# Attention stage: software pipelining across half-units, with the negation of the maxima and the sum copy moved from the scalar engine to the vector engine

A Trainium2 kernel in raw Bass, reviewed for correctness before it was run.

## The reference

~~~python
import numpy as np
import jax
import jax.numpy as jnp
def _softmax(x, axis=-1):
    return jax.nn.softmax(x, axis=axis)
def _gelu(x):
    return jax.nn.gelu(x, approximate=True)
def _silu(x):
    return jax.nn.silu(x)
def _sigmoid(x):
    return jax.nn.sigmoid(x)
def _layernorm(x, axis=-1, eps=1e-05):
    m = jnp.mean(x, axis=axis, keepdims=True)
    v = jnp.var(x, axis=axis, keepdims=True)
    return (x - m) / jnp.sqrt(v + eps)
def _scatter_add(tgt, idx, src, axis=0):
    return tgt.at[idx].add(src)
def _segment_sum(src, seg, n):
    return jax.ops.segment_sum(src, seg, n)
kernel_name = 'mk_macaron_d2_jaxref_r8_b50540'
def setup_inputs(seed: int=0):
    np.random.seed(seed)
    _w = jnp.asarray
    def _L0_attn_setup():
        import jax, jax.numpy as jnp
        import numpy as np
        D_MODEL = 128
        N_HEAD = 16
        N_KV_HEAD = 4
        HEAD_DIM = D_MODEL // N_HEAD
        N_GROUP = N_HEAD // N_KV_HEAD
        ROPE_BASE = 10000.0
        ROPE_DIM = HEAD_DIM
        def _rope_tables(seq_len, dtype):
            half = ROPE_DIM // 2
            inv_freq = 1.0 / ROPE_BASE ** (jnp.arange(0, half, dtype=jnp.float32) * 2.0 / ROPE_DIM)
            pos = jnp.arange(seq_len, dtype=jnp.float32)
            freqs = pos[:, None] * inv_freq[None, :]
            return (jnp.cos(freqs).astype(dtype), jnp.sin(freqs).astype(dtype))
        def _apply_rope(t):
            S = t.shape[2]
            cos, sin = _rope_tables(S, t.dtype)
            half = ROPE_DIM // 2
            t1 = t[..., :half]
            t2 = t[..., half:ROPE_DIM]
            rot = jnp.concatenate([t1 * cos - t2 * sin, t1 * sin + t2 * cos], axis=-1)
            if ROPE_DIM < t.shape[-1]:
                rot = jnp.concatenate([rot, t[..., ROPE_DIM:]], axis=-1)
            return rot
        key = jax.random.key(seed)
        ks = jax.random.split(key, 5)
        B, S = (1, 512)
        sd = 1.0 / np.sqrt(D_MODEL)
        x = jax.random.normal(ks[0], (B, S, D_MODEL), dtype=jnp.float32)
        w_q = jax.random.normal(ks[1], (D_MODEL, N_HEAD * HEAD_DIM), dtype=jnp.float32) * sd
        w_k = jax.random.normal(ks[2], (D_MODEL, N_KV_HEAD * HEAD_DIM), dtype=jnp.float32) * sd
        w_v = jax.random.normal(ks[3], (D_MODEL, N_KV_HEAD * HEAD_DIM), dtype=jnp.float32) * sd
        w_o = jax.random.normal(ks[4], (D_MODEL, D_MODEL), dtype=jnp.float32) * sd
        return {'x': x, 'w_q': w_q, 'w_k': w_k, 'w_v': w_v, 'w_o': w_o}
    _L0_attn_in = _L0_attn_setup()
    def _L0_ffn_setup():
        import jax, jax.numpy as jnp
        import numpy as np
        DIM = 128
        def _reference_tuple_inner(x, W_r, W_k, W_v, mu_r, mu_k):
            B, T, C = x.shape
            x_prev = jnp.concatenate([jnp.zeros((B, 1, C), x.dtype), x[:, :-1, :]], axis=1)
            xr = mu_r * x + (1.0 - mu_r) * x_prev
            xk = mu_k * x + (1.0 - mu_k) * x_prev
            r = jax.nn.sigmoid(jnp.einsum('btc,dc->btd', xr, W_r))
            k = jnp.einsum('btc,dc->btd', xk, W_k)
            k_act = jnp.square(jax.nn.relu(k))
            out = r * jnp.einsum('btc,dc->btd', k_act, W_v)
            new_state = x[:, -1, :]
            return (out, new_state)
        key = jax.random.key(seed)
        ks = jax.random.split(key, 6)
        B, T, C = (8, 256, DIM)
        x = jax.random.normal(ks[0], (B, T, C), dtype=jnp.float32)
        s = 1.0 / np.sqrt(C)
        W_r = jax.random.uniform(ks[1], (C, C), jnp.float32, -s, s)
        W_k = jax.random.uniform(ks[2], (C, C), jnp.float32, -s, s)
        W_v = jax.random.uniform(ks[3], (C, C), jnp.float32, -s, s)
        mu_r = jax.random.uniform(ks[4], (C,), jnp.float32)
        mu_k = jax.random.uniform(ks[5], (C,), jnp.float32)
        return {'x': x, 'W_r': W_r, 'W_k': W_k, 'W_v': W_v, 'mu_r': mu_r, 'mu_k': mu_k}
    _L0_ffn_in = _L0_ffn_setup()
    def _L1_attn_setup():
        import jax, jax.numpy as jnp
        import numpy as np
        key = jax.random.key(seed)
        ks = jax.random.split(key, 5)
        Bsz, T, d = (8, 256, 128)
        x = jax.random.normal(ks[0], (Bsz, T, d), dtype=jnp.float32)
        W_in = jax.random.normal(ks[1], (d, d), dtype=jnp.float32) * (1.0 / np.sqrt(d))
        b_in = jnp.zeros((d,), dtype=jnp.float32)
        log_A = -jnp.ones((d,), dtype=jnp.float32)
        B_vec = jax.random.normal(ks[2], (d,), dtype=jnp.float32) * 0.05
        C = jax.random.normal(ks[3], (d, d), dtype=jnp.float32) * 0.05
        D = jnp.zeros((d,), dtype=jnp.float32)
        return {'x': x, 'W_in': W_in, 'b_in': b_in, 'log_A': log_A, 'B_vec': B_vec, 'C': C, 'D': D}
    _L1_attn_in = _L1_attn_setup()
    def _L1_ffn_setup():
        import jax, jax.numpy as jnp
        import numpy as np
        TOP_K = 2
        def _ffn(x, gw, uw, dw):
            return jax.nn.silu(x @ gw.T) * (x @ uw.T) @ dw.T
        key = jax.random.key(seed)
        ks = jax.random.split(key, 8)
        w = lambda k, shape: jax.random.normal(k, shape, jnp.float32) * 0.02
        return dict(x=jax.random.normal(ks[0], (4, 256, 128), jnp.float32), gate_w=w(ks[1], (8, 128)), expert_gate=w(ks[2], (8, 352, 128)), expert_up=w(ks[3], (8, 352, 128)), expert_down=w(ks[4], (8, 128, 352)), shared_gate=w(ks[5], (352, 128)), shared_up=w(ks[6], (352, 128)), shared_down=w(ks[7], (128, 352)))
    _L1_ffn_in = _L1_ffn_setup()
    _d = {'L0_attn_x': _L0_attn_in['x'], 'L0_attn_w_q': _L0_attn_in['w_q'], 'L0_attn_w_k': _L0_attn_in['w_k'], 'L0_attn_w_v': _L0_attn_in['w_v'], 'L0_attn_w_o': _L0_attn_in['w_o'], 'L0_ffn_W_r': _L0_ffn_in['W_r'], 'L0_ffn_W_k': _L0_ffn_in['W_k'], 'L0_ffn_W_v': _L0_ffn_in['W_v'], 'L0_ffn_mu_r': _L0_ffn_in['mu_r'], 'L0_ffn_mu_k': _L0_ffn_in['mu_k'], 'L1_attn_W_in': _L1_attn_in['W_in'], 'L1_attn_b_in': _L1_attn_in['b_in'], 'L1_attn_log_A': _L1_attn_in['log_A'], 'L1_attn_B_vec': _L1_attn_in['B_vec'], 'L1_attn_C': _L1_attn_in['C'], 'L1_attn_D': _L1_attn_in['D'], 'L1_ffn_gate_w': _L1_ffn_in['gate_w'], 'L1_ffn_expert_gate': _L1_ffn_in['expert_gate'], 'L1_ffn_expert_up': _L1_ffn_in['expert_up'], 'L1_ffn_expert_down': _L1_ffn_in['expert_down'], 'L1_ffn_shared_gate': _L1_ffn_in['shared_gate'], 'L1_ffn_shared_up': _L1_ffn_in['shared_up'], 'L1_ffn_shared_down': _L1_ffn_in['shared_down']}
    _x0 = _d['L0_attn_x']
    _d['L0_attn_x'] = jax.random.normal(jax.random.fold_in(jax.random.key(seed), 1), (4, 1024, 128), dtype=_x0.dtype)
    del _x0
    return _d
def reference(L0_attn_x, L0_attn_w_q, L0_attn_w_k, L0_attn_w_v, L0_attn_w_o, L0_ffn_W_r, L0_ffn_W_k, L0_ffn_W_v, L0_ffn_mu_r, L0_ffn_mu_k, L1_attn_W_in, L1_attn_b_in, L1_attn_log_A, L1_attn_B_vec, L1_attn_C, L1_attn_D, L1_ffn_gate_w, L1_ffn_expert_gate, L1_ffn_expert_up, L1_ffn_expert_down, L1_ffn_shared_gate, L1_ffn_shared_up, L1_ffn_shared_down):
    def _L0_attn_ref(x, w_q, w_k, w_v, w_o):
        import jax, jax.numpy as jnp
        import numpy as np
        D_MODEL = 128
        N_HEAD = 16
        N_KV_HEAD = 4
        HEAD_DIM = D_MODEL // N_HEAD
        N_GROUP = N_HEAD // N_KV_HEAD
        ROPE_BASE = 10000.0
        ROPE_DIM = HEAD_DIM
        def _rope_tables(seq_len, dtype):
            half = ROPE_DIM // 2
            inv_freq = 1.0 / ROPE_BASE ** (jnp.arange(0, half, dtype=jnp.float32) * 2.0 / ROPE_DIM)
            pos = jnp.arange(seq_len, dtype=jnp.float32)
            freqs = pos[:, None] * inv_freq[None, :]
            return (jnp.cos(freqs).astype(dtype), jnp.sin(freqs).astype(dtype))
        def _apply_rope(t):
            S = t.shape[2]
            cos, sin = _rope_tables(S, t.dtype)
            half = ROPE_DIM // 2
            t1 = t[..., :half]
            t2 = t[..., half:ROPE_DIM]
            rot = jnp.concatenate([t1 * cos - t2 * sin, t1 * sin + t2 * cos], axis=-1)
            if ROPE_DIM < t.shape[-1]:
                rot = jnp.concatenate([rot, t[..., ROPE_DIM:]], axis=-1)
            return rot
        B, S, _ = x.shape
        q = (x @ w_q).reshape(B, S, N_HEAD, HEAD_DIM).transpose(0, 2, 1, 3)
        k = (x @ w_k).reshape(B, S, N_KV_HEAD, HEAD_DIM).transpose(0, 2, 1, 3)
        v = (x @ w_v).reshape(B, S, N_KV_HEAD, HEAD_DIM).transpose(0, 2, 1, 3)
        q = _apply_rope(q)
        k = _apply_rope(k)
        k = jnp.repeat(k, N_GROUP, axis=1)
        v = jnp.repeat(v, N_GROUP, axis=1)
        scale = 1.0 / jnp.sqrt(jnp.asarray(HEAD_DIM, dtype=x.dtype))
        scores = jnp.einsum('bhqd,bhkd->bhqk', q, k) * scale
        attn = jax.nn.softmax(scores, axis=-1)
        out = jnp.einsum('bhqk,bhkd->bhqd', attn, v)
        out = out.transpose(0, 2, 1, 3).reshape(B, S, D_MODEL)
        return out @ w_o
    def _L0_ffn_ref(x, W_r, W_k, W_v, mu_r, mu_k):
        import jax, jax.numpy as jnp
        import numpy as np
        DIM = 128
        def _reference_tuple_inner(x, W_r, W_k, W_v, mu_r, mu_k):
            B, T, C = x.shape
            x_prev = jnp.concatenate([jnp.zeros((B, 1, C), x.dtype), x[:, :-1, :]], axis=1)
            xr = mu_r * x + (1.0 - mu_r) * x_prev
            xk = mu_k * x + (1.0 - mu_k) * x_prev
            r = jax.nn.sigmoid(jnp.einsum('btc,dc->btd', xr, W_r))
            k = jnp.einsum('btc,dc->btd', xk, W_k)
            k_act = jnp.square(jax.nn.relu(k))
            out = r * jnp.einsum('btc,dc->btd', k_act, W_v)
            new_state = x[:, -1, :]
            return (out, new_state)
        return _reference_tuple_inner(x, W_r, W_k, W_v, mu_r, mu_k)[0]
    def _L1_attn_ref(x, W_in, b_in, log_A, B_vec, C, D):
        import jax, jax.numpy as jnp
        import numpy as np
        u = jnp.einsum('btd,de->bte', x, W_in) + b_in
        A = -jnp.exp(log_A)
        b = u * B_vec
        a = jnp.broadcast_to(A, b.shape)
        def combine(e1, e2):
            a1, b1 = e1
            a2, b2 = e2
            return (a1 * a2, b1 * a2 + b2)
        _, h_seq = jax.lax.associative_scan(combine, (a, b), axis=1)
        y = jnp.einsum('bts,sd->btd', h_seq, C)
        return y + x * D
    def _L1_ffn_ref(x, gate_w, expert_gate, expert_up, expert_down, shared_gate, shared_up, shared_down):
        import jax, jax.numpy as jnp
        import numpy as np
        TOP_K = 2
        def _ffn(x, gw, uw, dw):
            return jax.nn.silu(x @ gw.T) * (x @ uw.T) @ dw.T
        B, S, H = x.shape
        xf = x.reshape(-1, H)
        T = xf.shape[0]
        E = expert_gate.shape[0]
        shared = _ffn(xf, shared_gate, shared_up, shared_down)
        logits = xf @ gate_w.T
        probs = jax.nn.softmax(logits, axis=-1)
        topw, topi = jax.lax.top_k(probs, TOP_K)
        topw = topw / (topw.sum(-1, keepdims=True) + 1e-20)
        comb = jnp.zeros((T, E), xf.dtype).at[jnp.arange(T)[:, None], topi].add(topw)
        def body(acc, ws):
            gw, uw, dw, wcol = ws
            return (acc + _ffn(xf, gw, uw, dw) * wcol[:, None], None)
        routed, _ = jax.lax.scan(body, jnp.zeros_like(xf), (expert_gate, expert_up, expert_down, comb.T))
        return (shared + routed).reshape(B, S, H)
    x = L0_attn_x
    x = x + 0.5 * _L0_ffn_ref(_layernorm(x, axis=-1), L0_ffn_W_r, L0_ffn_W_k, L0_ffn_W_v, L0_ffn_mu_r, L0_ffn_mu_k)
    x = x + _L0_attn_ref(_layernorm(x, axis=-1), L0_attn_w_q, L0_attn_w_k, L0_attn_w_v, L0_attn_w_o)
    x = x + 0.5 * _L0_ffn_ref(_layernorm(x, axis=-1), L0_ffn_W_r, L0_ffn_W_k, L0_ffn_W_v, L0_ffn_mu_r, L0_ffn_mu_k)
    x = x + 0.5 * _L1_ffn_ref(_layernorm(x, axis=-1), L1_ffn_gate_w, L1_ffn_expert_gate, L1_ffn_expert_up, L1_ffn_expert_down, L1_ffn_shared_gate, L1_ffn_shared_up, L1_ffn_shared_down)
    x = x + _L1_attn_ref(_layernorm(x, axis=-1), L1_attn_W_in, L1_attn_b_in, L1_attn_log_A, L1_attn_B_vec, L1_attn_C, L1_attn_D)
    x = x + 0.5 * _L1_ffn_ref(_layernorm(x, axis=-1), L1_ffn_gate_w, L1_ffn_expert_gate, L1_ffn_expert_up, L1_ffn_expert_down, L1_ffn_shared_gate, L1_ffn_shared_up, L1_ffn_shared_down)
    return x
_drawn_inputs = setup_inputs
def setup_inputs(seed=0):
    import zlib
    import numpy as np
    out = dict(_drawn_inputs(seed))
    spreads = {'L1_attn_b_in': (0.0, 2.0), 'L1_attn_log_A': (-1.0, 0.6), 'L1_attn_D': (0.0, 0.1)}
    factors = {'L0_ffn_W_r': 3.146,
     'L0_ffn_mu_r': 6.183,
     'L1_ffn_gate_w': 8.0,
     'L1_ffn_expert_gate': 8.0,
     'L1_ffn_expert_up': 8.0,
     'L1_ffn_expert_down': 8.0,
     'L1_ffn_shared_gate': 5.918,
     'L1_ffn_shared_up': 5.873,
     'L1_ffn_shared_down': 5.898}
    for name, (base, spread) in spreads.items():
        noise = np.random.default_rng([zlib.crc32(name.encode()), seed]).standard_normal(out[name].shape)
        drawn = base * np.exp(spread * noise) if base else spread * noise
        out[name] = jnp.asarray(drawn.astype(out[name].dtype))
    for name, factor in factors.items():
        out[name] = (out[name] * factor).astype(out[name].dtype)
    return out
~~~

## The kernel before

This version passed the check below.

Parts that the change does not touch are left out, as marked.

~~~python
from contextlib import ExitStack
import numpy as np
import concourse.bass as bass
from concourse import mybir
F32 = mybir.dt.float32
BF16 = mybir.dt.bfloat16
ALU = mybir.AluOpType
ACT = mybir.ActivationFunctionType
AX = mybir.AxisListType
ds = bass.ds
P = 128
D = 128
B, T = 4, 1024
NT = B * T // P
TB = T // P
CH = 512
TC = CH // P
EPS = 1e-5
class Core:
    def __init__(self, nc, ctx):
        self.nc, self.ctx = nc, ctx
        self.stage = ""
    def sb(self, name, shape, dt=F32, ctx=None):
        return (ctx or self.ctx).enter_context(self.nc.sbuf_tensor(self.stage + name, shape, dt))
    def ps(self, name, shape, ctx, dt=F32):
        return ctx.enter_context(self.nc.psum_tensor(self.stage + name, shape, dt))
    def sem(self, name):
        return self.ctx.enter_context(self.nc.semaphore(self.stage + name))
# ... lines 29 to 35 left out
class Link:
    def __init__(self, eng, sem, base=0):
        self.eng, self.sem, self.base, self.n = eng, sem, base, 0
    def __call__(self, ins):
        ins.then_inc(self.sem, 1)
        self.n += 1
        self.eng.wait_ge(self.sem, self.base + self.n)
def sum_up(k, dve, written, count, passed, first, n):
    dve.wait_ge(written, count)
# ... lines 45 to 109 left out
def token_mix_stage(k, w):
# ... lines 111 to 116 left out
    with ExitStack() as ctx:
# ... lines 118 to 135 left out
        def _(dve):
# ... lines 137 to 139 left out
            with dve.Fori(0, B) as i:
                link = Link(dve, dve_link, i * links)
                for c in range(2):
                    dve.wait_ge(turned, nth(i * 2 + c))
                    normalise(k, dve, xn[c], i * TB + c * TC, TC).then_inc(xn_ready, 1)
                for c in range(2):
# ... lines 146 to 152 left out
                    dve.scalar_tensor_tensor(xk[c][:, :], diff[:, :], w["mu_k"][:, 0:1], xt[:, c * CH:(c + 1) * CH],
                                             ALU.mult, ALU.add).then_inc(mixed, 1)
                for c in range(2):
                    chunk = k.x[:, ds(i * TB + c * TC, TC), :]
                    dve.wait_ge(tanh_done, nth(i * 2 + c + 1))
                    dve.wait_ge(value_ready, nth(i * 2 + c + 1))
                    dve.scalar_tensor_tensor(prod[c][:, :, :], tanh[c][:, :, :], 1.0, value_ps[c][:, :, :],
                                             ALU.add, ALU.mult).then_inc(product_done, 1)
                    dve.wait_ge(product_done, nth(i * 2 + c + 1))
                    dve.scalar_tensor_tensor(chunk, prod[c][:, :, :], 0.25, chunk, ALU.mult, ALU.add).then_inc(added, 1)
                    sum_up(k, dve, added, nth(i * 2 + c + 1), passed, i * TB + c * TC, TC)
                assert link.n == links, link.n
        @block.tensor
        def _(pe):
            with pe.Fori(0, B) as i:
                for c in range(2):
                    pe.wait_ge(xn_ready, nth(i * 2 + c + 1))
                    pe.wait_ge(xt_ready, nth(i * 2 + c))
                    turn(k, pe, turn_ps[c], xn[c], TC).then_inc(turned, 1)
                for c in range(2):
                    pe.wait_ge(mixed, nth(i * 2 + c + 1))
# ... lines 174 to 188 left out
        def _(act):
            with act.Fori(0, B) as i:
                for c in range(2):
                    act.wait_ge(turned, nth(i * 2 + c + 1))
                    act.wait_ge(mixed, nth(i * 2))
                    act.activation(xt[:, 1 + c * CH:1 + (c + 1) * CH], turn_ps[c][:, :], ACT.Copy).then_inc(xt_ready, 1)
                for c in range(2):
                    act.wait_ge(key_ready, nth(i * 2 + c + 1))
# ... lines 197 to 201 left out
                    act.wait_ge(product_done, nth(i * 2 + c))
                    act.activation(tanh[c][:, :, :], gate_ps[c][:, :, :], ACT.Tanh, scale=0.5).then_inc(tanh_done, 1)
H, HKV, HD = 16, 4, 8
G = H // HKV
U = B * HKV
SCALE = float(1.0 / np.sqrt(np.float32(HD)))
PARTS = 3
SPLIT = PARTS * PARTS * HD
AUG = SPLIT + 2
VW = 32
KT = T // P
def rope_tables():
# ... lines 214 to 217 left out
    return np.tile(np.concatenate([cos, cos]), (H, 1)), np.tile(np.concatenate([-sin, sin]), (H, 1))
def after(eng, sem, n):
    if not isinstance(n, int) or n > 0:
        eng.wait_ge(sem, nth(n))
def project_stage(k, w, qd, kd):
    nc = k.nc
    names = ("xn_ready turned xt_ready q_ready q_rotated q_split1 q_rest q_split2 q_split3 k_ready k_rotated "
             "k_split1 k_rest k_split2 k_split3 v_ready v_copied v_filled tables_in")
    s, dve_link = k.sems(names), k.sem("dve_link")
# ... lines 227 to 229 left out
    with ExitStack() as ctx:
# ... lines 231 to 245 left out
        def _(sp):
            start(sp, [*s.values(), *q_out, k_out])
            for dst, src in ((cos[:, :], tables[0]), (sin[:, :], tables[1]),
                             (cos_k[0:32, :], tables[0, 0:32, 0:CH]), (cos_k[32:64, :], tables[0, 0:32, CH:T]),
                             (sin_k[0:32, :], tables[1, 0:32, 0:CH]), (sin_k[32:64, :], tables[1, 0:32, CH:T])):
                sp.dma_start(dst, src).then_inc(s["tables_in"], 16)
            with sp.Fori(0, B) as i:
                for c in range(2):
                    sp.wait_ge(s["q_split3"], nth(i * 2 + c + 1))
# ... lines 255 to 267 left out
        def _(pool):
            pool.memset(k.values[:, :, :, :], 0.0).then_inc(s["v_filled"], 1)
            pool.wait_ge(s["v_filled"], nth(1))
            pool.memset(k.values[:, :, :, HD:HD + 1], 1.0).then_inc(s["v_filled"], 1)
            pool.wait_ge(s["v_filled"], nth(2))
        @block.vector
        def _(dve):
            dve.wait_ge(s["tables_in"], nth(16 * 6))
            with dve.Fori(0, B) as i:
                link = Link(dve, dve_link, i * 3)
                for c in range(2):
                    dve.wait_ge(s["turned"], nth(i * 2 + c))
                    normalise(k, dve, xn[c], i * TB + c * TC, TC).then_inc(s["xn_ready"], 1)
                for c in range(2):
                    dve.wait_ge(s["q_ready"], nth(i * 2 + c + 1))
                    dve.wait_ge(s["q_split3"], nth(i * 2 + c))
                    dve.tensor_tensor(turn_cos[:, :], q_ps[c][:, :], cos[:, c * CH:(c + 1) * CH], ALU.mult)
                    link(dve.tensor_tensor(turn_sin[:, :], qs_ps[c][:, :], sin[:, c * CH:(c + 1) * CH], ALU.mult))
                    dve.tensor_tensor(rot[:, :], turn_cos[:, :], turn_sin[:, :], ALU.add).then_inc(s["q_rotated"], 1)
                    dve.wait_ge(s["q_split1"], nth(i * 2 + c + 1))
# ... lines 288 to 292 left out
                dve.wait_ge(s["k_split3"], nth(i))
                dve.tensor_tensor(kcos[:, :], key_ps[:, :], cos_k[:, :], ALU.mult)
                link(dve.tensor_tensor(ksin[:, :], keys_ps[:, :], sin_k[:, :], ALU.mult))
                dve.tensor_tensor(krot[:, :], kcos[:, :], ksin[:, :], ALU.add).then_inc(s["k_rotated"], 1)
                dve.wait_ge(s["k_split1"], nth(i + 1))
# ... lines 298 to 301 left out
        def _(pe):
            with pe.Fori(0, B) as i:
                for c in range(2):
                    pe.wait_ge(s["xn_ready"], nth(i * 2 + c + 1))
                    pe.wait_ge(s["xt_ready"], nth(i * 2 + c))
                    turn(k, pe, turn_ps, xn[c], TC).then_inc(s["turned"], 1)
                for c in range(2):
                    pe.wait_ge(s["xt_ready"], nth(i * 2 + c + 1))
# ... lines 310 to 325 left out
        def _(act):
            act.wait_ge(s["v_filled"], nth(2))
            with act.Fori(0, B) as i:
                for c in range(2):
                    act.wait_ge(s["turned"], nth(i * 2 + c + 1))
                    act.wait_ge(s["v_ready"], nth(i))
                    act.activation(xt[c][:, :], turn_ps[:, :], ACT.Copy).then_inc(s["xt_ready"], 1)
                for c in range(2):
                    act.wait_ge(s["q_rotated"], nth(i * 2 + c + 1))
                    act.wait_ge(q_out[c], nth(i * (16 * HKV)))
                    act.activation(q_parts[c][:, 0, :], rot[:, :], ACT.Copy).then_inc(s["q_split1"], 1)
                    act.wait_ge(s["q_rest"], nth(i * 2 + c + 1))
                    act.activation(q_parts[c][:, 1, :], turn_cos[:, :], ACT.Copy).then_inc(s["q_split2"], 1)
                act.wait_ge(s["k_rotated"], nth(i + 1))
                act.wait_ge(k_out, nth(i * (16 * 2 * HKV)))
                act.activation(k_parts[:, 0, :], krot[:, :], ACT.Copy).then_inc(s["k_split1"], 1)
                act.wait_ge(s["k_rest"], nth(i + 1))
                act.activation(k_parts[:, 1, :], kcos[:, :], ACT.Copy).then_inc(s["k_split2"], 1)
                act.wait_ge(s["v_ready"], nth(i + 1))
                for g in range(HKV):
                    last = act.activation(k.values[:, ds(i * HKV + g, 1), :, 0:HD].rearrange("p a t d -> p (a t) d"),
                                          v_ps[:, :, g * HD:(g + 1) * HD], ACT.Copy)
                last.then_inc(s["v_copied"], 1)
def attention_stage(k, qd, kd):
    nc = k.nc
    s = k.sems("s1_full s1_max st_full exp_done pv_done o_copied o_turned o_scaled m_turned m_copied m_split "
               "v_ready den_ready ones_set")
    q1_in, q2_in, m_in = ([k.sem(f"{n}{j}") for j in range(2)] for n in ("q1_in", "q2_in", "m_in"))
    LOADS = PARTS * (1 + 2 * PARTS)
    HT = KT // 2
    with ExitStack() as ctx:
        q1 = [k.sb(f"q1{j}", [SPLIT, 2, G, CH], BF16, ctx) for j in range(2)]
        k1 = [k.sb(f"k1{j}", [SPLIT, T], BF16, ctx) for j in range(2)]
        q2 = [k.sb(f"q2{j}", [AUG, 2, G, CH], BF16, ctx) for j in range(2)]
        k2 = [k.sb(f"k2{j}", [AUG, T], BF16, ctx) for j in range(2)]
        v2 = [k.sb(f"v2{j}", [P, KT, VW], ctx=ctx) for j in range(2)]
        maxima = [k.sb(f"maxima{j}", [P, 2, G, HT], ctx=ctx) for j in range(2)]
        minus_m = k.sb("minus_m", [G * HT, 2, P], BF16, ctx)
        weights = [k.sb(f"weights{j}", [P, G, CH], ctx=ctx) for j in range(2)]
        o_sb = k.sb("o_sb", [P, CH], ctx=ctx)
        den = k.sb("den", [P, HT, G, 1], ctx=ctx)
        s1_ps = [k.ps(f"s1{j}", [P, T], ctx) for j in range(2)]
        st_ps = [k.ps(f"st{j}", [P, CH], ctx) for j in range(2)]
        pv_ps = k.ps("pv", [P, CH], ctx)
        small_ps = k.ps("small", [P, HT, G, VW], ctx)
        small_flat = small_ps[:, :, :, :].rearrange("p t g v -> p (t g v)")
        block = ctx.enter_context(nc.Block())
        def unit(i, n):
            return i * 2 + n
        def exists(i, n):
            return not isinstance(i, int) or 2 * i + n < U
        @block.sync
        def _(sp):
            def load(q, kk, sem, i, n):
                u = unit(i, n)
                for a in range(PARTS):
                    sp.dma_start(kk[a * PARTS * HD:(a + 1) * PARTS * HD, :],
                                 kd[ds(u, 1), :, :, :].rearrange("a i d t -> (a i d) t")).then_inc(sem, 16)
                    for b in range(PARTS):
                        row = (a * PARTS + b) * HD
                        for half in range(2):
                            sp.dma_start(q[row:row + HD, half, :, :],
                                         qd[ds(u, 1), a, :, half * CH:(half + 1) * CH]
                                         .rearrange("a (r d) t -> d (a r) t", d=HD)).then_inc(sem, 16)
            def load1(i, n):
                load(q1[n % 2], k1[n % 2], q1_in[n % 2], i, n)
            def load2(i, n):
                load(q2[n % 2], k2[n % 2], q2_in[n % 2], i, n)
            def put_maxima(i, n, half):
                sp.wait_ge(s["m_split"], nth(unit(i, n) * 2 + half + 1))
                for part in range(2):
                    row = SPLIT + part
                    sp.dma_start(q2[n % 2][row:row + 1, half, :, :], minus_m[:, part, :])\
                      .then_inc(m_in[half], 16)
            def step(i, n):
                u = unit(i, n)
                if exists(i, n + 2):
                    sp.wait_ge(s["s1_full"], nth(u * 32 + 32))
                    load1(i, n + 2)
                if exists(i, n + 1):
                    after(sp, s["pv_done"], u * 16)
                    load2(i, n + 1)
                put_maxima(i, n, 1)
                if exists(i, n + 1):
                    put_maxima(i, n + 1, 0)
            start(sp, [*s.values(), *q1_in, *q2_in, *m_in])
            sp.wait_ge(s["ones_set"], nth(2))
            load1(0, 0)
            load2(0, 0)
            load1(0, 1)
            put_maxima(0, 0, 0)
            with sp.Fori(0, U // 2 - 1) as i:
                step(i, 0)
                step(i, 1)
            step(U // 2 - 1, 0)
            step(U // 2 - 1, 1)
        @block.gpsimd
        def _(pool):
            for j in range(2):
                pool.memset(k2[j][64:AUG, :], 1.0).then_inc(s["ones_set"], 1)
                pool.wait_ge(s["ones_set"], nth(j + 1))
            def copy_values(i, n):
                u = unit(i, n)
                if not (isinstance(i, int) and u == 0):
                    after(pool, s["pv_done"], (u - 1) * 16)
                pool.tensor_copy(v2[n % 2][:, :, :], k.values[:, ds(u, 1), :, :].rearrange("p a t v -> p (a t) v"))\
                    .then_inc(s["v_ready"], 1)
            copy_values(0, 0)
            with pool.Fori(0, U // 2 - 1) as i:
                copy_values(i, 1)
                copy_values(i, 2)
            copy_values(U // 2 - 1, 1)
        @block.tensor
        def _(pe):
            def pass1(i, n, half, m):
                step = half * 16 + m
                if not (isinstance(i, int) and unit(i, n) == 0 and step < 2):
                    after(pe, s["s1_max"], unit(i, n) * 32 + step - 1)
                t, r = m // G, m % G
                for j in range(2):
                    last = pe.matmul(s1_ps[m % 2][:, j * CH:(j + 1) * CH], q1[n % 2][:, half, r, t * P:(t + 1) * P],
                                     k1[n % 2][:, j * CH:(j + 1) * CH], start=True, stop=True)
                last.then_inc(s["s1_full"], 1)
            def turn_maxima(i, n, half):
                u = unit(i, n)
                pe.wait_ge(s["s1_max"], nth(u * 32 + (half + 1) * 16))
                after(pe, s["o_scaled"], u * 2 + half - 1 if not (isinstance(i, int) and 2 * i + n == 0) else 0)
                pe.transpose(small_flat[0:G * HT, 0:P], maxima[n % 2][:, half, :, :].rearrange("p g t -> p (g t)"),
                             k.ident[:, :]).then_inc(s["m_turned"], 1)
            def scores(i, n, half, kt, r):
                m = half * 32 + kt * 4 + r
                after(pe, s["exp_done"], unit(i, n) * 64 + max(m - 1, 0))
                pe.matmul(st_ps[m % 2][:, :], k2[n % 2][:, kt * P:(kt + 1) * P],
                          q2[n % 2][:, half, r, :], start=True, stop=True).then_inc(s["st_full"], 1)
            def values(i, n, half, kt):
                u = unit(i, n)
                pe.wait_ge(s["exp_done"], nth(u * 64 + half * 32 + kt * 4 + 4))
                if kt == 0:
                    after(pe, s["o_copied"], u * 2 + half)
                for r in range(G):
                    last = pe.matmul(pv_ps[r * 32:(r + 1) * 32, :], v2[n % 2][:, kt, :], weights[kt % 2][:, r, :],
                                     start=(kt == 0), stop=(kt == KT - 1))
                last.then_inc(s["pv_done"], 1)
            def turn_sums(i, n, half, turned):
                u = unit(i, n)
                pe.wait_ge(s["o_copied"], nth(u * 2 + half + 1))
                pe.wait_ge(s["m_split"], nth(turned))
                after(pe, s["o_scaled"], u * 2 + half)
                for t in range(HT):
                    last = pe.transpose(small_flat[:, t * P:(t + 1) * P], o_sb[:, t * P:(t + 1) * P], k.ident[:, :])
                last.then_inc(s["o_turned"], 1)
            def half_unit(i, n, half):
                u, more = unit(i, n), exists(i, n + 1)
                if half == 0:
                    pe.wait_ge(q2_in[n % 2], nth((i + n // 2 + 1) * (16 * LOADS)))
                    pe.wait_ge(s["v_ready"], nth(u + 1))
                    if more:
                        pe.wait_ge(q1_in[(n + 1) % 2], nth((i + (n + 1) // 2 + 1) * (16 * LOADS)))
                pe.wait_ge(m_in[half], nth((u + 1) * 32))
                for kt in range(KT):
                    last_one = kt == KT - 1
                    if kt == 2 and half == 0:
                        turn_maxima(i, n, 1)
                    if kt == 2 and half == 1 and more:
                        turn_maxima(i, n + 1, 0)
                    scores(i, n, half, kt, 0)
                    scores(i, n, half, kt, 1)
                    if more and not last_one:
                        pass1(i, n + 1, half, 2 * kt)
                    scores(i, n, half, kt, 2)
                    if more and not last_one:
                        pass1(i, n + 1, half, 2 * kt + 1)
                    scores(i, n, half, kt, 3)
                    if kt:
                        values(i, n, half, kt - 1)
                values(i, n, half, KT - 1)
                if more:
                    pass1(i, n + 1, half, 14)
                    pass1(i, n + 1, half, 15)
                turn_sums(i, n, half, u * 2 + half + 2 if more or not half else u * 2 + 2)
            pe.wait_ge(q1_in[0], nth(16 * LOADS))
            for half in range(2):
                for m in range(16):
                    pass1(0, 0, half, m)
                    if half == 1 and m == 2:
                        turn_maxima(0, 0, 0)
            with pe.Fori(0, U // 2 - 1) as i:
                for n in range(2):
                    half_unit(i, n, 0)
                    half_unit(i, n, 1)
            for n in range(2):
                half_unit(U // 2 - 1, n, 0)
                half_unit(U // 2 - 1, n, 1)
        @block.vector
        def _(dve):
            def take_maximum(i, n, half, m):
                dve.wait_ge(s["s1_full"], nth(unit(i, n) * 32 + half * 16 + m + 1))
                dve.reduce_max(maxima[n % 2][:, half, m % G, m // G:m // G + 1], s1_ps[m % 2][:, :], AX.X)\
                   .then_inc(s["s1_max"], 1)
            def reuse_maxima(i, n):
                if not (isinstance(i, int) and 2 * i + n < 2):
                    after(dve, s["m_turned"], unit(i, n) * 2 - 2)
            def split_maxima(i, n, half):
                dve.wait_ge(s["m_copied"], nth(unit(i, n) * 2 + half + 1))
                dve.scalar_tensor_tensor(minus_m[:, 1, :], small_flat[0:G * HT, 0:P], -1.0, minus_m[:, 0, :],
                                         ALU.mult, ALU.subtract).then_inc(s["m_split"], 1)
            def scale_sums(i, n, half):
                u = unit(i, n)
                dve.wait_ge(s["o_turned"], nth(u * 2 + half + 1))
                dve.reciprocal(den[:, :, :, :], small_ps[:, :, :, HD:HD + 1]).then_inc(s["den_ready"], 1)
                dve.wait_ge(s["den_ready"], nth(u * 2 + half + 1))
                out = k.attended[:, ds(u, 1), half * HT:(half + 1) * HT, :].rearrange("p a t (g d) -> p (a t) g d", d=HD)
                dve.tensor_tensor(out, small_ps[:, :, :, 0:HD], den[:, :, :, :].to_broadcast([P, HT, G, HD]), ALU.mult)\
                   .then_inc(s["o_scaled"], 1)
            def half_unit(i, n, half):
                more = exists(i, n + 1)
                if more and half == 0:
                    reuse_maxima(i, n + 1)
                for m in range(16):
                    if more:
                        take_maximum(i, n + 1, half, m)
                    if m == 7:
                        if half == 0:
                            split_maxima(i, n, 1)
                        elif more:
                            split_maxima(i, n + 1, 0)
                scale_sums(i, n, half)
            for half in range(2):
                for m in range(16):
                    take_maximum(0, 0, half, m)
                    if half == 1 and m == 7:
                        split_maxima(0, 0, 0)
            with dve.Fori(0, U // 2 - 1) as i:
                for n in range(2):
                    half_unit(i, n, 0)
                    half_unit(i, n, 1)
            for n in range(2):
                half_unit(U // 2 - 1, n, 0)
                half_unit(U // 2 - 1, n, 1)
        @block.scalar
        def _(act):
            def copy_maxima(i, n, half):
                u = unit(i, n)
                act.wait_ge(s["m_turned"], nth(u * 2 + half + 1))
                if half:
                    act.wait_ge(m_in[0], nth((u + 1) * 32))
                else:
                    after(act, m_in[1], u * 32)
                act.activation(minus_m[:, 0, :], small_flat[0:G * HT, 0:P], ACT.Copy, scale=-1.0).then_inc(s["m_copied"], 1)
            def half_unit(i, n, half):
                u, more = unit(i, n), exists(i, n + 1)
                for kt in range(KT):
                    m = half * 8 + kt
                    after(act, s["pv_done"], u * 16 + max(m - 1, 0))
                    for r in range(G):
                        act.wait_ge(s["st_full"], nth(u * 64 + m * 4 + r + 1))
                        act.activation(weights[kt % 2][:, r, :], st_ps[r % 2][:, :], ACT.Exp, scale=SCALE)\
                           .then_inc(s["exp_done"], 1)
                    if kt == 2:
                        if half == 0:
                            copy_maxima(i, n, 1)
                        elif more:
                            copy_maxima(i, n + 1, 0)
                act.wait_ge(s["pv_done"], nth(u * 16 + half * 8 + 8))
                after(act, s["o_turned"], u * 2 + half)
                act.activation(o_sb[:, :], pv_ps[:, :], ACT.Copy).then_inc(s["o_copied"], 1)
            copy_maxima(0, 0, 0)
            with act.Fori(0, U // 2 - 1) as i:
                for n in range(2):
                    half_unit(i, n, 0)
                    half_unit(i, n, 1)
            for n in range(2):
                half_unit(U // 2 - 1, n, 0)
                half_unit(U // 2 - 1, n, 1)
def attention_out_stage(k, w):
    nc = k.nc
    s, passed = k.sems("gathered turned at_ready out_ready added"), k.sem("passed")
    with ExitStack() as ctx:
        at_rows = [k.sb(f"rows{c}", [P, TC, D], ctx=ctx) for c in range(2)]
        at_cols = [k.sb(f"cols{c}", [P, CH], ctx=ctx) for c in range(2)]
        turn_ps = [k.ps(f"turn{c}", [P, CH], ctx) for c in range(2)]
        out_ps = [k.ps(f"out{c}", [P, TC, D], ctx) for c in range(2)]
        block = ctx.enter_context(nc.Block())
        @block.sync
        def _(sp):
            start(sp, s.values())
        @block.scalar
        def _(act):
            with act.Fori(0, B) as i:
                for c in range(2):
                    act.wait_ge(s["turned"], nth(i * 2 + c))
                    for g in range(HKV):
                        last = act.activation(at_rows[c][:, :, g * 32:(g + 1) * 32],
                                              k.attended[:, ds(i * HKV + g, 1), c * TC:(c + 1) * TC, :]
                                              .rearrange("p a t v -> p (a t) v"), ACT.Copy)
                    last.then_inc(s["gathered"], 1)
                for c in range(2):
                    act.wait_ge(s["turned"], nth(i * 2 + c + 1))
                    act.wait_ge(s["out_ready"], nth(i * 2 + c))
                    act.activation(at_cols[c][:, :], turn_ps[c][:, :], ACT.Copy).then_inc(s["at_ready"], 1)
        @block.tensor
        def _(pe):
            with pe.Fori(0, B) as i:
                for c in range(2):
                    pe.wait_ge(s["gathered"], nth(i * 2 + c + 1))
                    pe.wait_ge(s["at_ready"], nth(i * 2 + c))
                    turn(k, pe, turn_ps[c], at_rows[c], TC).then_inc(s["turned"], 1)
                for c in range(2):
                    pe.wait_ge(s["at_ready"], nth(i * 2 + c + 1))
# ... lines 635 to 640 left out
        def _(dve):
            with dve.Fori(0, B) as i:
                for c in range(2):
                    chunk = k.x[:, ds(i * TB + c * TC, TC), :]
# ... lines 645 to 647 left out
E = 8
F = 352
HID = [(0, 128), (128, 128), (256, 96)]
def route(k, dve, link, t, logits, shifted_ready, exp_ready, count):
# ... lines 652 to 659 left out
    link(dve.reciprocal(t["two"][:, :, :], t["one"][:, :, :]))
    link(dve.tensor_tensor(t["prob"][:, :, :], t["prob"][:, :, :], wide(t["two"][:, :, :]), ALU.mult))
    def pick(values, top, hot):
        link(dve.reduce_max(top, values, AX.X))
        link(dve.tensor_tensor(hot, values, wide(top), ALU.is_equal))
        link(dve.tensor_tensor(t["shifted"][:, :, :], hot, rank, ALU.mult))
        link(dve.reduce_max(t["place"][:, :, :], t["shifted"][:, :, :], AX.X))
        link(dve.tensor_tensor(hot, rank, wide(t["place"][:, :, :]), ALU.is_equal))
    pick(t["prob"][:, :, :], t["one"][:, :, :], t["hot1"][:, :, :])
    link(dve.scalar_tensor_tensor(t["rest"][:, :, :], t["hot1"][:, :, :], -2.0, t["prob"][:, :, :], ALU.mult, ALU.add))
    pick(t["rest"][:, :, :], t["two"][:, :, :], t["hot2"][:, :, :])
    link(dve.tensor_tensor(t["hot1"][:, :, :], t["hot1"][:, :, :], t["hot2"][:, :, :], ALU.add))
    link(dve.scalar_tensor_tensor(t["one"][:, :, :], t["one"][:, :, :], 1e-20, t["two"][:, :, :], ALU.add, ALU.add))
    link(dve.reciprocal(t["two"][:, :, :], t["one"][:, :, :]))
    link(dve.scalar_tensor_tensor(t["hot1"][:, :, :], t["hot1"][:, :, :], 0.5, t["prob"][:, :, :], ALU.mult, ALU.mult))
    link(dve.tensor_tensor(t["comb"][:, :, :], t["hot1"][:, :, :], wide(t["two"][:, :, :]), ALU.mult))
ROUTE_LINKS = 20
def moe_stage(k, w):
    nc = k.nc
    s = k.sems("xn_ready turned xt_ready logits_ready shifted_ready exp_ready gate_ready silu_done hidden_done "
               "down_done added")
    passed, dve_link = k.sem("passed"), k.sem("dve_link")
    EXPERTS = E + 1
    with ExitStack() as ctx:
# ... lines 684 to 696 left out
        def _(sp):
            start(sp, s.values())
        STEPS = [(c, e) for c in range(2) for e in range(EXPERTS)]
        NS, NH = len(STEPS), len(STEPS) * len(HID)
        @block.vector
        def _(dve):
            links = ROUTE_LINKS
            with dve.Fori(0, B) as i:
                link = Link(dve, dve_link, i * links)
                for c in range(2):
                    dve.wait_ge(s["turned"], nth(i * 2 + c))
                    normalise(k, dve, xn[c], i * TB + c * TC, TC).then_inc(s["xn_ready"], 1)
                dve.wait_ge(s["logits_ready"], nth(i + 1))
                route(k, dve, link, t, logits_ps[:, :, :], s["shifted_ready"], s["exp_ready"], i + 1)
                def add(n):
# ... lines 712 to 715 left out
                    if e == E:
                        chunk = k.x[:, ds(i * TB + c * TC, TC), :]
                        last = dve.scalar_tensor_tensor(chunk, down_ps[n % 2][:, :, :], 0.5, chunk, ALU.mult, ALU.add)
                    else:
                        for j in range(TC):
                            tile = k.x[:, ds(i * TB + c * TC + j, 1), :].rearrange("p a d -> p (a d)")
                            last = dve.scalar_tensor_tensor(tile, down_ps[n % 2][:, j, :], t["comb"][:, c * TC + j, e:e + 1],
                                                            tile, ALU.mult, ALU.add)
                    last.then_inc(s["added"], 1)
                for n in range(NS):
                    for m, (_, width) in enumerate(HID):
                        q = n * len(HID) + m
                        dve.wait_ge(s["silu_done"], nth(i * NH + q + 1))
                        if m == 0:
                            after(dve, s["down_done"], i * NS + n - 1 if n else i * NS)
                        dve.tensor_tensor(hidden[n % 2][m][0:width, :], silu[q % 2][0:width, :], up_ps[q % 2][0:width, :],
                                          ALU.mult).then_inc(s["hidden_done"], 1)
                        if m == 1 and n:
                            add(n - 1)
                add(NS - 1)
# ... lines 736 to 738 left out
        def _(pe):
            with pe.Fori(0, B) as i:
                for c in range(2):
                    pe.wait_ge(s["xn_ready"], nth(i * 2 + c + 1))
                    pe.wait_ge(s["xt_ready"], nth(i * 2 + c))
                    turn(k, pe, turn_ps, xn[c], TC).then_inc(s["turned"], 1)
                pe.wait_ge(s["xt_ready"], nth(i * 2 + 2))
                for j in range(TB):
# ... lines 747 to 749 left out
                def up(n, m):
                    c, e = STEPS[n]
                    first, width = HID[m]
                    q = n * len(HID) + m
                    after(pe, s["hidden_done"], i * NH + (q - 1 if q > 1 else 0))
                    pe.matmul(gate_ps[q % 2][0:width, :], w["gate"][:, e, first:first + width], xt[c][:, :],
                              start=True, stop=True)
# ... lines 757 to 775 left out
        def _(act):
            with act.Fori(0, B) as i:
                for c in range(2):
                    act.wait_ge(s["turned"], nth(i * 2 + c + 1))
                    act.wait_ge(s["gate_ready"], nth(i * NH))
                    act.activation(xt[c][:, :], turn_ps[:, :], ACT.Copy).then_inc(s["xt_ready"], 1)
                act.wait_ge(s["shifted_ready"], nth(i + 1))
                act.activation(t["prob"][:, :, :], t["shifted"][:, :, :], ACT.Exp).then_inc(s["exp_ready"], 1)
# ... lines 784 to 788 left out
def recurrence_stage(k, w):
# ... lines 790 to 792 left out
    with ExitStack() as ctx:
# ... lines 794 to 807 left out
        def _(dve):
# ... lines 809 to 812 left out
            dve.wait_ge(s["exp_ready"], nth(1))
            dve.tensor_scalar(decay[:, :], decay[:, :], one_decay[:, 0:1], None, ALU.mult).then_inc(s["consts"], 1)
            dve.wait_ge(s["consts"], nth(2))
            with dve.Fori(0, B) as i:
                for c in range(2):
                    dve.wait_ge(s["turned"], nth(i * 2 + c))
                    normalise(k, dve, xn[c], i * TB + c * TC, TC).then_inc(s["xn_ready"], 1)
                for c in range(2):
# ... lines 821 to 832 left out
        def _(pe):
            pe.wait_ge(s["consts"], nth(2))
            with pe.Fori(0, B) as i:
                for c in range(2):
                    pe.wait_ge(s["xn_ready"], nth(i * 2 + c + 1))
                    pe.wait_ge(s["xt_ready"], nth(i * 2 + c))
                    turn(k, pe, turn_ps[c], xn[c], TC).then_inc(s["turned"], 1)
                for c in range(2):
                    pe.wait_ge(s["xt_ready"], nth(i * 2 + c + 1))
# ... lines 842 to 851 left out
        def _(act):
            act.activation(one_decay[:, :], w["log_a"][:, :], ACT.Exp).then_inc(s["exp_ready"], 1)
            act.wait_ge(s["consts"], nth(2))
            with act.Fori(0, B) as i:
                for c in range(2):
                    act.wait_ge(s["turned"], nth(i * 2 + c + 1))
                    act.wait_ge(s["out_ready"], nth(i * 2))
                    act.activation(xt[c][:, :], turn_ps[c][:, :], ACT.Copy).then_inc(s["xt_ready"], 1)
                for c in range(2):
                    act.wait_ge(s["input_ready"], nth(i * 2 + c + 1))
                    act.wait_ge(s["scanned"], nth(i * 2 + c))
                    act.activation(drive[c][:, :], in_ps[c][:, :], ACT.Identity, bias=bias[:, 0:1],
                                   scale=w["b_vec"][:, 0:1]).then_inc(s["driven"], 1)
def store_stage(k, out):
    nc = k.nc
# ... lines 867 to 874 left out
WEIGHTS = {
# ... lines 876 to 880 left out
def macaron_kernel(nc, x, sources, out):
    with ExitStack() as ctx:
# ... lines 883 to 888 left out
        qd = nc.dram_tensor("query_parts", (U, PARTS, G * HD, T), BF16).ap()
        kd = nc.dram_tensor("key_parts", (U, PARTS, HD, T), BF16).ap()
# ... lines 891 to 933 left out
def kernel(**inputs):
# ... lines 935 to 940 left out
    aps = {n: nc.dram_tensor(n, v.shape, F32, kind="ExternalInput").ap() for n, v in arrays.items()}
    out = nc.dram_tensor("out_x", (B, T, D), F32, kind="ExternalOutput").ap()
# ... lines 943 to 945 left out
~~~

## The change

The attention stage is rescheduled so that the scalar engine runs nothing but exponentials. Negating the row maxima and copying the weighted sums out of PSUM become vector-engine work. A shared `run` helper rotates the loop by one half-unit: the last value product, the sum transposes and the scaling of one half are carried out inside the next half, behind its first scores. A prologue and a tail handle the ends, and several waits are loosened to the exact count that frees each buffer.

~~~diff
--- before.py
+++ after.py
@@ -373,8 +373,19 @@
         def unit(i, n):
             return i * 2 + n
         def exists(i, n):
             return not isinstance(i, int) or 2 * i + n < U
+        def run(eng, half_unit):
+            half_unit(0, 0, 0, None)
+            with eng.Fori(0, U // 2 - 1) as i:
+                half_unit(i, 0, 1, (0, 0))
+                half_unit(i, 1, 0, (0, 1))
+                half_unit(i, 1, 1, (1, 0))
+                half_unit(i, 2, 0, (1, 1))
+            i = U // 2 - 1
+            half_unit(i, 0, 1, (0, 0))
+            half_unit(i, 1, 0, (0, 1))
+            half_unit(i, 1, 1, (1, 0))
         @block.sync
         def _(sp):
             def load(q, kk, sem, i, n):
                 u = unit(i, n)
@@ -445,17 +456,16 @@
                 for j in range(2):
                     last = pe.matmul(s1_ps[m % 2][:, j * CH:(j + 1) * CH], q1[n % 2][:, half, r, t * P:(t + 1) * P],
                                      k1[n % 2][:, j * CH:(j + 1) * CH], start=True, stop=True)
                 last.then_inc(s["s1_full"], 1)
-            def turn_maxima(i, n, half):
-                u = unit(i, n)
-                pe.wait_ge(s["s1_max"], nth(u * 32 + (half + 1) * 16))
-                after(pe, s["o_scaled"], u * 2 + half - 1 if not (isinstance(i, int) and 2 * i + n == 0) else 0)
+            def turn_maxima(i, n, half, scaled):
+                pe.wait_ge(s["s1_max"], nth(unit(i, n) * 32 + (half + 1) * 16))
+                after(pe, s["o_scaled"], scaled)
                 pe.transpose(small_flat[0:G * HT, 0:P], maxima[n % 2][:, half, :, :].rearrange("p g t -> p (g t)"),
                              k.ident[:, :]).then_inc(s["m_turned"], 1)
             def scores(i, n, half, kt, r):
                 m = half * 32 + kt * 4 + r
-                after(pe, s["exp_done"], unit(i, n) * 64 + max(m - 1, 0))
+                after(pe, s["exp_done"], unit(i, n) * 64 + m - 1)
                 pe.matmul(st_ps[m % 2][:, :], k2[n % 2][:, kt * P:(kt + 1) * P],
                           q2[n % 2][:, half, r, :], start=True, stop=True).then_inc(s["st_full"], 1)
             def values(i, n, half, kt):
                 u = unit(i, n)
@@ -465,58 +475,50 @@
                 for r in range(G):
                     last = pe.matmul(pv_ps[r * 32:(r + 1) * 32, :], v2[n % 2][:, kt, :], weights[kt % 2][:, r, :],
                                      start=(kt == 0), stop=(kt == KT - 1))
                 last.then_inc(s["pv_done"], 1)
-            def turn_sums(i, n, half, turned):
-                u = unit(i, n)
-                pe.wait_ge(s["o_copied"], nth(u * 2 + half + 1))
-                pe.wait_ge(s["m_split"], nth(turned))
-                after(pe, s["o_scaled"], u * 2 + half)
+            def turn_sums(halves):
+                pe.wait_ge(s["o_copied"], nth(halves))
+                pe.wait_ge(s["m_split"], nth(halves + 1 if not isinstance(halves, int) else min(halves + 1, 2 * U)))
+                after(pe, s["o_scaled"], halves - 1)
                 for t in range(HT):
                     last = pe.transpose(small_flat[:, t * P:(t + 1) * P], o_sb[:, t * P:(t + 1) * P], k.ident[:, :])
                 last.then_inc(s["o_turned"], 1)
-            def half_unit(i, n, half):
+            def half_unit(i, n, half, before):
                 u, more = unit(i, n), exists(i, n + 1)
                 if half == 0:
                     pe.wait_ge(q2_in[n % 2], nth((i + n // 2 + 1) * (16 * LOADS)))
                     pe.wait_ge(s["v_ready"], nth(u + 1))
                     if more:
                         pe.wait_ge(q1_in[(n + 1) % 2], nth((i + (n + 1) // 2 + 1) * (16 * LOADS)))
                 pe.wait_ge(m_in[half], nth((u + 1) * 32))
                 for kt in range(KT):
-                    last_one = kt == KT - 1
-                    if kt == 2 and half == 0:
-                        turn_maxima(i, n, 1)
-                    if kt == 2 and half == 1 and more:
-                        turn_maxima(i, n + 1, 0)
+                    if kt == 3 and half == 0:
+                        turn_maxima(i, n, 1, u * 2)
+                    if kt == 3 and half == 1 and more:
+                        turn_maxima(i, n + 1, 0, u * 2 + 1)
                     scores(i, n, half, kt, 0)
                     scores(i, n, half, kt, 1)
-                    if more and not last_one:
-                        pass1(i, n + 1, half, 2 * kt)
-                    scores(i, n, half, kt, 2)
-                    if more and not last_one:
-                        pass1(i, n + 1, half, 2 * kt + 1)
-                    scores(i, n, half, kt, 3)
                     if kt:
                         values(i, n, half, kt - 1)
-                values(i, n, half, KT - 1)
-                if more:
-                    pass1(i, n + 1, half, 14)
-                    pass1(i, n + 1, half, 15)
-                turn_sums(i, n, half, u * 2 + half + 2 if more or not half else u * 2 + 2)
+                    elif before:
+                        values(i, *before, KT - 1)
+                    scores(i, n, half, kt, 2)
+                    scores(i, n, half, kt, 3)
+                    if more:
+                        pass1(i, n + 1, half, 2 * kt)
+                        pass1(i, n + 1, half, 2 * kt + 1)
+                    if kt == 1 and before:
+                        turn_sums(u * 2 + half)
             pe.wait_ge(q1_in[0], nth(16 * LOADS))
             for half in range(2):
                 for m in range(16):
                     pass1(0, 0, half, m)
                     if half == 1 and m == 2:
-                        turn_maxima(0, 0, 0)
-            with pe.Fori(0, U // 2 - 1) as i:
-                for n in range(2):
-                    half_unit(i, n, 0)
-                    half_unit(i, n, 1)
-            for n in range(2):
-                half_unit(U // 2 - 1, n, 0)
-                half_unit(U // 2 - 1, n, 1)
+                        turn_maxima(0, 0, 0, 0)
+            run(pe, half_unit)
+            values(U // 2 - 1, 1, 1, KT - 1)
+            turn_sums(2 * U)
         @block.vector
         def _(dve):
             def take_maximum(i, n, half, m):
                 dve.wait_ge(s["s1_full"], nth(unit(i, n) * 32 + half * 16 + m + 1))
@@ -525,79 +527,66 @@
             def reuse_maxima(i, n):
                 if not (isinstance(i, int) and 2 * i + n < 2):
                     after(dve, s["m_turned"], unit(i, n) * 2 - 2)
             def split_maxima(i, n, half):
-                dve.wait_ge(s["m_copied"], nth(unit(i, n) * 2 + half + 1))
+                u = unit(i, n)
+                dve.wait_ge(s["m_turned"], nth(u * 2 + half + 1))
+                if half:
+                    dve.wait_ge(m_in[0], nth((u + 1) * 32))
+                else:
+                    after(dve, m_in[1], u * 32)
+                dve.tensor_scalar(minus_m[:, 0, :], small_flat[0:G * HT, 0:P], -1.0, None, ALU.mult).then_inc(s["m_copied"], 1)
+                dve.wait_ge(s["m_copied"], nth(u * 2 + half + 1))
                 dve.scalar_tensor_tensor(minus_m[:, 1, :], small_flat[0:G * HT, 0:P], -1.0, minus_m[:, 0, :],
                                          ALU.mult, ALU.subtract).then_inc(s["m_split"], 1)
+            def copy_sums(halves):
+                dve.wait_ge(s["pv_done"], nth(halves * KT))
+                after(dve, s["o_turned"], halves - 1)
+                dve.tensor_copy(o_sb[:, :], pv_ps[:, :]).then_inc(s["o_copied"], 1)
             def scale_sums(i, n, half):
                 u = unit(i, n)
                 dve.wait_ge(s["o_turned"], nth(u * 2 + half + 1))
                 dve.reciprocal(den[:, :, :, :], small_ps[:, :, :, HD:HD + 1]).then_inc(s["den_ready"], 1)
                 dve.wait_ge(s["den_ready"], nth(u * 2 + half + 1))
                 out = k.attended[:, ds(u, 1), half * HT:(half + 1) * HT, :].rearrange("p a t (g d) -> p (a t) g d", d=HD)
                 dve.tensor_tensor(out, small_ps[:, :, :, 0:HD], den[:, :, :, :].to_broadcast([P, HT, G, HD]), ALU.mult)\
                    .then_inc(s["o_scaled"], 1)
-            def half_unit(i, n, half):
+            def half_unit(i, n, half, before):
                 more = exists(i, n + 1)
                 if more and half == 0:
                     reuse_maxima(i, n + 1)
+                if before:
+                    copy_sums(unit(i, n) * 2 + half)
                 for m in range(16):
                     if more:
                         take_maximum(i, n + 1, half, m)
-                    if m == 7:
+                    if m == 4 and before:
+                        scale_sums(i, *before)
+                    if m == 9:
                         if half == 0:
                             split_maxima(i, n, 1)
                         elif more:
                             split_maxima(i, n + 1, 0)
-                scale_sums(i, n, half)
             for half in range(2):
                 for m in range(16):
                     take_maximum(0, 0, half, m)
                     if half == 1 and m == 7:
                         split_maxima(0, 0, 0)
-            with dve.Fori(0, U // 2 - 1) as i:
-                for n in range(2):
-                    half_unit(i, n, 0)
-                    half_unit(i, n, 1)
-            for n in range(2):
-                half_unit(U // 2 - 1, n, 0)
-                half_unit(U // 2 - 1, n, 1)
+            run(dve, half_unit)
+            copy_sums(2 * U)
+            scale_sums(U // 2 - 1, 1, 1)
         @block.scalar
         def _(act):
-            def copy_maxima(i, n, half):
+            def half_unit(i, n, half, before):
                 u = unit(i, n)
-                act.wait_ge(s["m_turned"], nth(u * 2 + half + 1))
-                if half:
-                    act.wait_ge(m_in[0], nth((u + 1) * 32))
-                else:
-                    after(act, m_in[1], u * 32)
-                act.activation(minus_m[:, 0, :], small_flat[0:G * HT, 0:P], ACT.Copy, scale=-1.0).then_inc(s["m_copied"], 1)
-            def half_unit(i, n, half):
-                u, more = unit(i, n), exists(i, n + 1)
                 for kt in range(KT):
                     m = half * 8 + kt
-                    after(act, s["pv_done"], u * 16 + max(m - 1, 0))
+                    after(act, s["pv_done"], u * 16 + m - 1)
                     for r in range(G):
                         act.wait_ge(s["st_full"], nth(u * 64 + m * 4 + r + 1))
                         act.activation(weights[kt % 2][:, r, :], st_ps[r % 2][:, :], ACT.Exp, scale=SCALE)\
                            .then_inc(s["exp_done"], 1)
-                    if kt == 2:
-                        if half == 0:
-                            copy_maxima(i, n, 1)
-                        elif more:
-                            copy_maxima(i, n + 1, 0)
-                act.wait_ge(s["pv_done"], nth(u * 16 + half * 8 + 8))
-                after(act, s["o_turned"], u * 2 + half)
-                act.activation(o_sb[:, :], pv_ps[:, :], ACT.Copy).then_inc(s["o_copied"], 1)
-            copy_maxima(0, 0, 0)
-            with act.Fori(0, U // 2 - 1) as i:
-                for n in range(2):
-                    half_unit(i, n, 0)
-                    half_unit(i, n, 1)
-            for n in range(2):
-                half_unit(U // 2 - 1, n, 0)
-                half_unit(U // 2 - 1, n, 1)
+            run(act, half_unit)
 def attention_out_stage(k, w):
     nc = k.nc
     s, passed = k.sems("gathered turned at_ready out_ready added"), k.sem("passed")
     with ExitStack() as ctx:
~~~

## The check

The check is the build for the chip, then a run in the instruction-level simulator with its race detector on. The run must end, and the outputs must be finite and agree with the reference within bounds. The ways it can end:

A. it passes
B. a data race: two accesses to the same memory (SBUF, PSUM or DRAM) that nothing orders, a PSUM bank conflict among them
C. a semaphore race: a wait that different increments can meet, or an increment or clear that is not ordered with a wait and can change what the wait sees
D. deadlock or hang: instructions wait on each other for ever, whether the build finds the cycle, the simulator stops, or the run times out
E. NaN or inf turns up in an output or on the way
F. wrong values: finite, but they differ from the reference by more than the check allows
G. a read of memory that was never written or still holds another tile's data, or an access out of bounds
H. the build refuses the kernel: no space, an operand or instruction that the hardware rules do not allow, or a check of the builder such as low-precision accumulation
I. the chip stops the program with an error

## The review, before the run

Indices first, because `run` rotates the loop. It emits half 0 of unit 0, then seven trips of (2i,1), (2i+1,0), (2i+1,1), (2i+2,0), then (14,1), (15,0), (15,1). That is 1 + 28 + 3 = 32 halves, each once and in order. Every `before` names the preceding half, including `half_unit(i, 2, 0, (1, 1))`. With n=2, `q2_in[0]` is awaited at (i+2)·336 and `q1_in[1]` at (i+2)·336, which are the load counts for units 2i+2 and 2i+3. The highest prefetched unit in the loop is 2·6+3 = 15.

`pv_ps`: PE writes it and DVE now reads it. `copy_sums(h)` waits for `pv_done` at 8h, reached by `values(i, *before, KT - 1)` at kt 0. The next overwrite, `values(..., 0)` at kt 1, waits for `o_copied` at 2u+half = h. Nothing else reads this bank.

`o_sb`: `copy_sums(h)` waits for `o_turned` at h-1, and `turn_sums(h)` waits for `o_copied` at h.

`small_ps` is one bank shared by two kinds of transpose and deserves the least trust. In half h the order is:
- `turn_sums(h)` at kt 1, after `m_split` h+1 and `o_scaled` h-1.
- `scale_sums` after maximum 4, on `o_turned` h.
- `turn_maxima` at kt 3, which waits for `o_scaled` at 2u or 2u+1. Both equal h.
- The split after maximum 9, on `m_turned`.

The next `turn_sums` then waits for that split. In the first half there are no sums, and the earlier maxima read is ordered through `m_split`, the DMA and `m_in[0]`. The final `min(halves + 1, 2 * U)` gives 32, the true total.

`minus_m`: DVE writes both parts. Part 1 waits for `m_copied` after part 0. Before overwriting, it waits for `m_in[0]` at 32(u+1) or `m_in[1]` at 32u, which is the preceding pair of DMA reads. Those increments cannot run ahead, since the next pair needs a later split.

`st_ps`: score m waits for `exp_done` at 64u+m-1, which covers m-2, the last user of that buffer. `weights`: the exponential waits for `pv_done` at 16u+m-1, which covers tile m-2. At kt 1 this includes the carried tile 7. The value -1 occurs only with an integer unit 0, where `after` skips it. In the loop the smallest counts are 31 and 7.

`v2`, `q2` and `k2`: pool and SP still wait for whole units in `pv_done`. The last product of a unit now lands at kt 0 of the next one. SP's `load2` and pool's copy come a little later but before anyone needs them. `maxima` reuse waits for `m_turned` at 2u'-2, and the last of those transposes was issued in the previous unit.

Deadlock: DVE opens a half with `copy_sums`, blocked until PE's kt 0. PE gets there needing only `m_in`, loads, pool's copy and old exponentials, all produced by earlier halves. PE at kt 1 needs `o_copied`, which DVE performs before any new maximum. `scale_sums` follows maximum 4, whose scores come at kt 2, after `turn_sums`. PE at kt 3 needs `o_scaled`; by then pass-1 steps 4 and 5 are issued, so DVE can proceed. The split after maximum 9 needs step 9, at kt 4, after `turn_maxima`. ACT's kt 1 needs the carried product, issued at PE's kt 0 before score 2. In unit 15 there are no maxima and the same order holds.

Tail: tile 7 gives `pv_done` 256, then `copy_sums(32)`, `turn_sums(32)` and the final `scale_sums` close at 32 each.

Operands and numerics: `tensor_scalar` with `None, ALU.mult` is already used in the recurrence stage. Each new DVE instruction has one PSUM tensor input, which the Trainium skill's PSUM page allows, and the outputs are in SBUF. The bf16 high part plus residual is the same arithmetic as before. PSUM stays at 4+2+1+1 = 8 banks.

Chances: A 91%, B 3%, C 1%, D 2%, E 0.5%, F 1%, G 0.5%, H 1%, I 0%.

Forecast: A.

## The result

The version passed the check.

## Why

The version before the change passed and so did this one. A single passing run cannot show which waits are essential, so what follows is read from the code. Every broken variant below is not run.

**Rotation.** `run` emits 1 + 4·7 + 3 = 32 half-units, and each `before` is the half just ahead. Let h = 2u + half. The carried product is issued at kt 0 by `values(i, *before, KT - 1)`, and it brings `pv_done` to 8h. The first `copy_sums` has h = 1 and the tail call has h = 32, waiting for 256. Emitting a half twice would shift every later count; an off-by-one in `before` would leave the counts alone but make the carried steps wait for, read or write the wrong half.

**`pv_ps`.** `copy_sums` waits on `nth(halves * KT)` before it reads. The next product with `kt == 0` starts a new accumulation and waits for `o_copied` at h. It is issued at kt 1, behind the carried product. Without that wait PE could overwrite sums that DVE is still reading.

**`small_ps`.** Sum transposes and maxima transposes alternate in one bank:
- `turn_sums(h)` waits for `m_split` at h + 1, the split made in the half before.
- `turn_maxima` waits for `o_scaled` at `u * 2` or `u * 2 + 1`, which is h.
- `scale_sums` and `split_maxima` wait for `o_turned` and `m_turned`.

At the end `min(halves + 1, 2 * U)` holds the wait at 32. A plain `halves + 1` would ask for 33 in the last call, and `m_split` never gets there.

**Position of `turn_maxima`.** This is a tight ordering. On PE, kt 2 issues pass-1 steps 4 and 5, and kt 3 then opens with `turn_maxima`, waiting for `o_scaled` h. On DVE, `take_maximum` number 4 comes first and `scale_sums` follows. So step 4 is out before PE blocks. Left at `kt == 2`, as in the old code, PE's `turn_maxima` would stand ahead of step 4. PE would wait for `scale_sums`, while DVE, still ahead of `scale_sums`, waited at maximum 4 for step 4. Wherever both `more` and `before` hold, that is a deadlock.

**`st_ps` and `weights`.** Score m waits for `exp_done` at `unit(i, n) * 64 + m - 1`, so score m − 2, the last user of that buffer, has been read. The exponential of tile m waits for `pv_done` at `u * 16 + m - 1`, which covers tile m − 2. Dropping `max(m - 1, 0)` is safe: −1 arises only for integer unit 0, where `after` emits no wait. In the loop the smallest values are 31 and 7. For `st_ps`, a lower count by one would allow a buffer to be overwritten while it is in use.

**`minus_m`.** DVE writes both parts. Before part 0 it waits for the preceding pair of DMA reads, on `m_in[0]` at 32(u + 1) or `m_in[1]` at 32u. Part 1 reads part 0 after waiting for `m_copied`. The residual is taken from the stored bf16 value, so the second part makes up for whatever rounding the first received, up to the second part's own bf16 rounding.

**Whole-unit buffers.** `load2` still waits for `pv_done` at 16u and pool's copy for 16(u − 1). Both counts now arrive at kt 0 of the following unit, well before the new data is needed.

The evidence does not say whether the schedule is faster, how near the values lie to the bounds, or whether any single wait is redundant.

## On a chip

No chip run is shown, so timing and behaviour on silicon stay open. The Trainium skill's PSUM page says that two engines on one bank and quadrant at the same time raise an error and can return wrong data; the semaphore orders in the code are meant to exclude that for `small_ps`, `pv_ps`, `st_ps` and `s1_ps`, and the pass was obtained in a simulator only.

## The review in hindsight

The forecast was right. Two steps decided it. The first wrote the waits of the sum path and of `turn_maxima` in terms of h, and the other changed waits in terms of u and m, and checked them against the accesses they order, including the clamp at 32. The second walked PE and DVE side by side through kt 0 to 4: "by then pass-1 steps 4 and 5 are issued, so DVE can proceed." That is the reason the move from `kt == 2` to `kt == 3` matters, though the review did not say that the old position would have deadlocked.

One precedent was weaker than it sounded. The recurrence stage's `tensor_scalar` takes a per-partition pointer, `one_decay[:, 0:1]`, while the new call takes the immediate `-1.0` and reads PSUM. It supports the call form with `None, ALU.mult`, not this exact combination of operands. The build accepted it.

## What to carry to other kernels

When part of one loop step is carried into the next, give every step a global index and rewrite each wait as a function of it, with separate checks of the prologue, the first loop trip and the tail totals. When two engines interleave several jobs in a shared buffer, list both engines' instructions in code order and check that what one needs is issued before the other blocks; moving a call by one tile can close a cycle. When a job moves to another engine, carry its waits along and keep a semaphore between dependent instructions on that engine, since the Trainium skill's VectorE page reports stale reads without one.
